# A change to a kernel

A Trainium2 kernel in raw Bass. Each change is traced through the code before it is run; then its result is given, and at the end why.

## The inputs

From the reference program:

~~~python
kernel_name = 'mk_adj_preln_d4_adj_r2_a666d0'
~~~

The reference program's inputs, by name, type and shape:

~~~text
x: float32 [4096, 128]
adj: float32 [4096, 4096]
L0_gnn_kernel: float32 [128, 128]
L0_gnn_bias: float32 [128]
L1_gnn_W1: float32 [128, 128]
L1_gnn_b1: float32 [128]
L1_gnn_W2: float32 [128, 128]
L1_gnn_b2: float32 [128]
L2_gnn_weight: float32 [3, 128, 128]
L2_gnn_bias: float32 [128]
L3_gnn_weight: float32 [128, 128]
~~~

## The kernel

This version passes the check below.

~~~python
from contextlib import ExitStack
import numpy as np
import concourse.bass as bass
from concourse import mybir
F32 = mybir.dt.float32
F32R = mybir.dt.float32r
ACT = mybir.ActivationFunctionType
ALU = mybir.AluOpType
N = 4096
P = 128
BANK = 512
SEG = 1024
SEGS = N // SEG
TILES = N // P
SUB = SEG // P
PRODUCTS = 6
EPS = 1e-5
WEIGHTS = 7
BIASES = 4
RESIDENT = [15, 31]
RAW = 5
SPLIT = 4
STREAMED = [j for j in range(TILES) if j not in RESIDENT]
LOADS = len(STREAMED) // RAW
assert len(STREAMED) % RAW == 0 and TILES % SPLIT == 0
SUMMED = {0: (4, 22, 24, 26, 29), 1: (20, 21, 23, 27, 30), 2: (1, 6, 10, 15, 19),
          4: (8, 13, 16, 18, 25, 28, 31), 5: (0, 2, 3, 5, 7, 9, 11, 12, 14, 17)}
SUMMED_BY_PE = (2, 5, 7, 11)
assert sorted(sum(SUMMED.values(), ())) == list(range(TILES))
START = -1
NORMED = (START, 0, 2, 4)
PLAIN = (1, 3)
NORM = [("center", 7), ("square", 11), ("variance", 14), ("weight", 14), ("deviation", 19),
        ("inverse_deviation", 20), ("scale", 20), ("split_high", 22), ("split_low", 23)]
WEIGHT_ONLY = [("evacuate", 4), ("weight", 7), ("split_high", 11), ("split_low", 12)]
STEPS = {
    0: [("evacuate", 4), ("residual", 5)] + NORM,
    1: WEIGHT_ONLY,
    2: [("evacuate", 4), ("residual", 5)] + NORM
       + [("diagonal", 21), ("broadcast", 24), ("normed", 29)],
    3: WEIGHT_ONLY,
    4: [("residual", 5)] + NORM,
    5: [("divide", 3)],
}
START_STEPS = [("center", 0), ("square", 1), ("variance", 3), ("weight", 3), ("deviation", 4),
               ("inverse_deviation", 5), ("scale", 5), ("split_high", 6), ("split_low", 7)]
OWN_STEPS = {
    2: [("degree", 26), ("keep_degree", 31)],
    5: [("merge", 16), ("degree", 20), ("inverse_degree", 25), ("spread_degree", 27),
        ("copy_degree", 31)],
}
def steps_after(p, q, j):
    first = isinstance(q, int)
    if p == 0 and first:
        quarter = j // SUB + 1
        steps = [(s, START, quarter) for s, at in START_STEPS if at == j % SUB and quarter < SEGS]
    else:
        kind, done = (p - 1, SEGS - 1) if first else (p, q - 1)
        steps = [(s, kind, done) for s, at in STEPS[kind] if at == j]
    return steps + [(s, p, q) for s, at in OWN_STEPS.get(p, []) if at == j]
def added_by_dve(p, first):
    return [j for j in SUMMED.get(p, ()) if first or p < PRODUCTS - 1 or j not in SUMMED_BY_PE]
def epilogues_before(kinds, kind):
    return SEGS * sum(k in kinds for k in range(START, kind))
def build(nc, adj_tiles, x_t, weights, biases, out_t):
    ctx = ExitStack()
    with ctx:
        def sbuf(name, shape, dtype=F32):
            return ctx.enter_context(nc.sbuf_tensor(name, shape, dtype))
        def psum(name, shape):
            return ctx.enter_context(nc.psum_tensor(name, shape, F32))
        def semaphore(name):
            return ctx.enter_context(nc.semaphore(name))
        g_high = [sbuf(f"g_high{i}", [P, N], F32R) for i in range(2)]
        g_low = [sbuf(f"g_low{i}", [P, N], F32R) for i in range(2)]
        x = sbuf("x", [P, N])
        h2 = sbuf("h2", [P, N])
        sums = sbuf("sums", [P, SEG])
        kept = sbuf("kept", [P, len(RESIDENT), N])
        raw = sbuf("raw", [P, RAW, SEG])
        a_high = sbuf("a_high", [P, SPLIT, SEG], F32R)
        a_low = sbuf("a_low", [P, SPLIT, SEG], F32R)
        scratch = sbuf("scratch", [P, SEG])
        squares = sbuf("squares", [P, SEG])
        h = sbuf("h", [P, SEG])
        w = sbuf("w", [P, WEIGHTS, P])
        w_next = sbuf("w_next", [P, 2, P])
        b = sbuf("b", [P, BIASES])
        identity = sbuf("identity", [P, P])
        identity_r = sbuf("identity_r", [P, P], F32R)
        centering = sbuf("centering", [P, P])
        ones = sbuf("ones", [P, P])
        average = sbuf("average", [P, 1])
        eps = sbuf("eps", [P, 1])
        std = sbuf("std", [P, SUB])
        rstd = sbuf("rstd", [P, SUB])
        degrees = sbuf("degrees", [P, SEGS * SUB])
        inverse = sbuf("inverse", [P, SUB])
        acc = psum("acc", [P, 2, SEG])
        centered = psum("centered", [P, SEG])
        g_psum = psum("g_psum", [P, SEG])
        raw_loaded = [semaphore(f"raw_loaded{i}") for i in range(RAW)]
        kept_loaded = [semaphore(f"kept_loaded{i}") for i in range(len(RESIDENT))]
        x_loaded = [semaphore(f"x_loaded{i}") for i in range(SEGS)]
        small_loaded = semaphore("small_loaded")
        zeroed = semaphore("zeroed")
        identity_made = semaphore("identity_made")
        constants_made = semaphore("constants_made")
        high_ready = semaphore("high_ready")
        low_ready = semaphore("low_ready")
        tile_added = semaphore("tile_added")
        tile_used = semaphore("tile_used")
        evacuated = semaphore("evacuated")
        x_ready = semaphore("x_ready")
        center_done = semaphore("center_done")
        square_ready = semaphore("square_ready")
        relu_ready = semaphore("relu_ready")
        variance_done = semaphore("variance_done")
        std_ready = semaphore("std_ready")
        rstd_ready = semaphore("rstd_ready")
        weight_done = semaphore("weight_done")
        scaled = semaphore("scaled")
        g_high_ready = semaphore("g_high_ready")
        g_ready = semaphore("g_ready")
        diagonal_ready = semaphore("diagonal_ready")
        broadcast_done = semaphore("broadcast_done")
        h2_ready = semaphore("h2_ready")
        h2_used = semaphore("h2_used")
        merged = semaphore("merged")
        degree_done = semaphore("degree_done")
        degree_kept = semaphore("degree_kept")
        degree_summed = semaphore("degree_summed")
        inverse_ready = semaphore("inverse_ready")
        inverse_diagonal = semaphore("inverse_diagonal")
        spread_done = semaphore("spread_done")
        spread_ready = semaphore("spread_ready")
        divided = semaphore("divided")
        out_ready = semaphore("out_ready")
        out_stored = semaphore("out_stored")
        W0, W1, W2, K0, K1, K2, W3 = (w[:, i, :] for i in range(7))
        TWICE_K2, K0_LESS_K2 = w_next[:, 0, :], w_next[:, 1, :]
        WEIGHT = {START: W0, 0: W1, 1: W2, 2: TWICE_K2, 3: identity[:], 4: W3}
        def columns(tensor, q, first=0, size=SEG):
            return tensor[:, bass.ds(q * SEG + first, size)]
        def each_sub(ap):
            return ap.rearrange("p (s f) -> p s f", s=SUB)
        def spread(column):
            return column.unsqueeze(2).broadcast_to([P, SUB, P])
        def tile_count(p, q, j):
            return (p * SEGS + q) * TILES + j + 1
        def added_count(p, q, j):
            if j < 0 and isinstance(q, int):
                p, q, j = p - 1, SEGS - 1, j + TILES
                first = False
            elif j < 0:
                later = sum(i > j + TILES for i in added_by_dve(p, False))
                assert later == sum(i > j + TILES for i in added_by_dve(p, True))
                return added_count(p, q, 0) - (0 in added_by_dve(p, False)) - later
            else:
                first = isinstance(q, int)
            before = sum(len(added_by_dve(i, True)) + (SEGS - 1) * len(added_by_dve(i, False))
                         for i in range(p))
            if not first:
                before += len(added_by_dve(p, True)) + (q - 1) * len(added_by_dve(p, False))
            return before + sum(i <= j for i in added_by_dve(p, first))
        def run_segments(engine, segment):
            for p in range(PRODUCTS):
                segment(p, 0)
                with engine.Fori(1, SEGS) as q:
                    segment(p, q)
        block = ctx.enter_context(nc.Block())
        @block.sync
        def _(sp):
            def segment(p, q):
                first = isinstance(q, int)
                for j in range(TILES):
                    source = adj_tiles[bass.ds(q * TILES + j, 1), :, :].rearrange("t p c -> (t p) c")
                    if j in RESIDENT:
                        if p == 0:
                            r = RESIDENT.index(j)
                            sp.dma_start(columns(kept[:, r, :], q), source).then_inc(kept_loaded[r], 16)
                        continue
                    k = STREAMED.index(j)
                    if p or not first or k >= RAW:
                        before = STREAMED[k - RAW] - (TILES if k < RAW else 0)
                        owner = p - 1 if k < RAW and first else p
                        owner_first = k >= RAW if first else False
                        if before % TILES in added_by_dve(owner, owner_first):
                            sp.wait_ge(tile_added, added_count(p, q, before))
                        else:
                            sp.wait_ge(low_ready, tile_count(p, q, before))
                    sp.dma_start(raw[:, k % RAW, :], source).then_inc(raw_loaded[k % RAW], 16)
            sp.dma_start(columns(x, 0), columns(x_t, 0)).then_inc(x_loaded[0], 16)
            run_segments(sp, segment)
        @block.gpsimd
        def _(pool):
            nc.gpsimd.memset(identity[:], 0.0).then_inc(zeroed, 1)
            pool.wait_ge(zeroed, 1)
            nc.gpsimd.affine_select(out=identity[:], in_=identity[:], compare_op=ALU.not_equal,
                                    fill=1.0, base=0, pattern=[[-1, P]],
                                    channel_multiplier=1).then_inc(identity_made, 1)
            with pool.Fori(0, SEGS) as q:
                pool.wait_ge(out_ready, q + 1)
                pool.dma_start(columns(out_t, q), columns(x, q)).then_inc(out_stored, 16)
                pool.wait_ge(out_stored, (q + 1) * 16)
        def tile_of(p, q, j):
            if j in RESIDENT:
                return kept[:, RESIDENT.index(j), bass.ds(q * SEG, SEG)]
            return raw[:, STREAMED.index(j) % RAW, :]
        @block.scalar
        def _(act):
            act.dma_start(w[:], weights).then_inc(small_loaded, 16)
            act.dma_start(b[:], biases).then_inc(small_loaded, 16)
            for q in range(1, SEGS):
                act.dma_start(columns(x, q), columns(x_t, q)).then_inc(x_loaded[q], 16)
            act.wait_ge(constants_made, 1)
            def evacuate(kind, q):
                act.wait_ge(tile_used, tile_count(kind, q, TILES - 1))
                y = acc[:, q % 2, :]
                if kind == 3:
                    step = nc.scalar.activation(h[:], y, ACT.Copy)
                else:
                    bias = b[:, kind:kind + 1]
                    step = nc.scalar.activation(h[:] if kind == 1 else scratch[:], y, ACT.Relu, bias=bias)
                step.then_inc(evacuated, 1)
            def square(kind, q):
                e = epilogues_before(NORMED, kind) + q
                act.wait_ge(center_done, e + 1)
                nc.scalar.activation(squares[:], centered[:], ACT.Square).then_inc(square_ready, 1)
                nc.scalar.activation(h[:], centered[:], ACT.Relu).then_inc(relu_ready, 1)
            def deviation(kind, q):
                e = epilogues_before(NORMED, kind) + q
                act.wait_ge(variance_done, e + 1)
                nc.scalar.activation(std[:], centered[:, 0:SUB], ACT.Sqrt,
                                     bias=eps[:]).then_inc(std_ready, 1)
            def split_high(kind, q):
                if kind in NORMED:
                    act.wait_ge(scaled, epilogues_before(NORMED, kind) + q + 1)
                    source = scratch
                else:
                    act.wait_ge(weight_done, (kind + 1) * SEGS + q + 1)
                    source = g_psum
                nc.scalar.activation(columns(g_high[(kind + 1) % 2], q), source[:],
                                     ACT.Copy).then_inc(g_high_ready, 1)
            def copy_degree(kind, q):
                act.wait_ge(spread_done, q + 1)
                nc.scalar.activation(squares[:], centered[:], ACT.Copy).then_inc(spread_ready, 1)
            steps = dict(evacuate=evacuate, square=square, deviation=deviation,
                         split_high=split_high, copy_degree=copy_degree)
            def segment(p, q):
                for j in range(TILES):
                    if j not in RESIDENT:
                        k = STREAMED.index(j)
                        act.wait_ge(raw_loaded[k % RAW], 16 * ((p * SEGS + q) * LOADS + k // RAW + 1))
                    elif p == 0:
                        act.wait_ge(kept_loaded[RESIDENT.index(j)], 16 * (q + 1))
                    if p or not isinstance(q, int) or j >= SPLIT:
                        act.wait_ge(tile_used, tile_count(p, q, j) - SPLIT)
                    nc.scalar.activation(a_high[:, j % SPLIT, :], tile_of(p, q, j),
                                         ACT.Copy).then_inc(high_ready, 1)
                    for step, kind, done in steps_after(p, q, j):
                        if step in steps:
                            steps[step](kind, done)
            for step, _ in START_STEPS:
                if step in steps:
                    steps[step](START, 0)
            run_segments(act, segment)
        @block.vector
        def _(dve):
            dve.wait_ge(identity_made, 1)
            dve.wait_ge(small_loaded, 32)
            nc.vector.memset(ones[:], 1.0)
            nc.vector.memset(average[:], 1.0 / P)
            nc.vector.memset(eps[:], EPS)
            nc.vector.tensor_copy(identity_r[:], identity[:])
            nc.vector.tensor_scalar(centering[:], identity[:], 1.0 / P, None, ALU.subtract)
            nc.vector.tensor_scalar(TWICE_K2, K2, 2.0, None, ALU.mult)
            nc.vector.tensor_tensor(K0_LESS_K2, K0, K2, ALU.subtract).then_inc(constants_made, 1)
            def residual(kind, q):
                if kind == 4:
                    dve.wait_ge(tile_used, tile_count(kind, q, TILES - 1))
                    step = nc.vector.scalar_tensor_tensor(columns(x, q), acc[:, q % 2, :], b[:, 3:4],
                                                          columns(x, q), ALU.add, ALU.add)
                else:
                    dve.wait_ge(evacuated, kind * SEGS + q + 1)
                    step = nc.vector.tensor_tensor(columns(x, q), columns(x, q), scratch[:], ALU.add)
                step.then_inc(x_ready, 1)
            def inverse_deviation(kind, q):
                e = epilogues_before(NORMED, kind) + q
                dve.wait_ge(std_ready, e + 1)
                nc.vector.reciprocal(rstd[:], std[:]).then_inc(rstd_ready, 1)
                dve.wait_ge(rstd_ready, e + 1)
            def scale(kind, q):
                dve.wait_ge(weight_done, (kind + 1) * SEGS + q + 1)
                nc.vector.tensor_tensor(each_sub(scratch[:]), each_sub(g_psum[:]), spread(rstd[:]),
                                        ALU.mult).then_inc(scaled, 1)
            def split_low(kind, q):
                dve.wait_ge(g_high_ready, (kind + 1) * SEGS + q + 1)
                source = scratch if kind in NORMED else g_psum
                nc.vector.tensor_tensor(columns(g_low[(kind + 1) % 2], q), source[:],
                                        columns(g_high[(kind + 1) % 2], q).bitcast(F32),
                                        ALU.subtract).then_inc(g_ready, 1)
            def diagonal(kind, q):
                nc.vector.tensor_tensor(each_sub(squares[:]),
                                        identity[:].unsqueeze(1).broadcast_to([P, SUB, P]),
                                        spread(rstd[:]), ALU.mult).then_inc(diagonal_ready, 1)
            def normed(kind, q):
                dve.wait_ge(broadcast_done, q + 1)
                nc.vector.tensor_tensor(columns(h2, q), h[:], centered[:], ALU.mult).then_inc(h2_ready, 1)
            def merge(p, q):
                if not isinstance(q, int):
                    dve.wait_ge(tile_used, tile_count(p, q, SUMMED_BY_PE[-1]))
                    dve.wait_ge(tile_added, added_count(p, q, dict(OWN_STEPS[5])["merge"]))
                    nc.vector.tensor_tensor(columns(h2, q), columns(h2, q), centered[:],
                                            ALU.add).then_inc(merged, 1)
            def keep_degree(p, q):
                dve.wait_ge(degree_done, q + 1)
                nc.vector.tensor_copy(degrees[:, bass.ds(q * SUB, SUB)],
                                      g_psum[:, 0:SUB]).then_inc(degree_kept, 1)
            def inverse_degree(p, q):
                dve.wait_ge(degree_done, SEGS + q + 1)
                nc.vector.tensor_tensor(inverse[:], degrees[:, bass.ds(q * SUB, SUB)],
                                        centered[:, 0:SUB], ALU.add).then_inc(degree_summed, 1)
                dve.wait_ge(degree_summed, q + 1)
                nc.vector.reciprocal(inverse[:], inverse[:]).then_inc(inverse_ready, 1)
                dve.wait_ge(inverse_ready, q + 1)
                nc.vector.tensor_tensor(each_sub(scratch[:]),
                                        identity[:].unsqueeze(1).broadcast_to([P, SUB, P]),
                                        spread(inverse[:]), ALU.mult).then_inc(inverse_diagonal, 1)
            def divide(p, q):
                dve.wait_ge(tile_used, tile_count(p, q, TILES - 1))
                dve.wait_ge(spread_ready, q + 1)
                nc.vector.tensor_tensor(scratch[:], acc[:, q % 2, :], squares[:],
                                        ALU.mult).then_inc(divided, 1)
                dve.wait_ge(divided, q + 1)
                nc.vector.tensor_tensor(columns(x, q), columns(x, q), scratch[:],
                                        ALU.add).then_inc(out_ready, 1)
            def add_tile(p, q, j):
                first = isinstance(q, int)
                mine = added_by_dve(p, first)
                if p in (0, 4) and j == mine[0]:
                    if p == 4:
                        dve.wait_ge(h2_used, q + 1)
                    step = nc.vector.tensor_copy(columns(h2, q), tile_of(p, q, j))
                else:
                    dve.wait_ge(tile_added, added_count(p, q, j) - 1)
                    if p == 5 and j == mine[-1] and not first:
                        dve.wait_ge(merged, q)
                    out = sums[:] if p in (2, 5) and j == mine[-1] else columns(h2, q)
                    step = nc.vector.tensor_tensor(out, columns(h2, q), tile_of(p, q, j), ALU.add)
                step.then_inc(tile_added, 1)
            steps = dict(residual=residual, inverse_deviation=inverse_deviation, scale=scale,
                         split_low=split_low, diagonal=diagonal, normed=normed, merge=merge,
                         keep_degree=keep_degree, inverse_degree=inverse_degree, divide=divide)
            def segment(p, q):
                for j in range(TILES):
                    dve.wait_ge(high_ready, tile_count(p, q, j))
                    nc.vector.tensor_tensor(a_low[:, j % SPLIT, :], tile_of(p, q, j),
                                            a_high[:, j % SPLIT, :].bitcast(F32),
                                            ALU.subtract).then_inc(low_ready, 1)
                    if j in added_by_dve(p, isinstance(q, int)):
                        add_tile(p, q, j)
                    for step, kind, done in steps_after(p, q, j):
                        if step in steps:
                            steps[step](kind, done)
            for step, _ in START_STEPS:
                if step in steps:
                    steps[step](START, 0)
            run_segments(dve, segment)
            divide(PRODUCTS - 1, SEGS - 1)
        @block.tensor
        def _(pe):
            pe.wait_ge(constants_made, 1)
            def halves(out, lhsT, rhs, start=True, stop=True):
                for s in range(0, SEG, BANK):
                    last = nc.tensor.matmul(out[:, s:s + BANK], lhsT, rhs(s), start=start, stop=stop)
                return last
            def center(kind, q):
                e = epilogues_before(NORMED, kind) + q
                if kind > START or q:
                    pe.wait_ge(std_ready, e)
                if kind == START:
                    pe.wait_ge(x_loaded[q], 16)
                else:
                    pe.wait_ge(x_ready, epilogues_before((0, 2, 4), kind) + q + 1)
                halves(centered, centering[:], lambda s: columns(x, q, s, BANK)).then_inc(center_done, 1)
            def variance(kind, q):
                e = epilogues_before(NORMED, kind) + q
                pe.wait_ge(square_ready, e + 1)
                pe.wait_ge(relu_ready, e + 1)
                for s in range(SUB):
                    last = nc.tensor.matmul(centered[:, s:s + 1], squares[:, s * P:s * P + P], average[:],
                                            start=True, stop=True)
                last.then_inc(variance_done, 1)
            def weight(kind, q):
                if kind in PLAIN:
                    pe.wait_ge(evacuated, kind * SEGS + q + 1)
                for s in range(SUB):
                    last = nc.tensor.matmul(g_psum[:, s * P:s * P + P], h[:, s * P:s * P + P],
                                            WEIGHT[kind], start=True, stop=True)
                last.then_inc(weight_done, 1)
            def broadcast(kind, q):
                pe.wait_ge(diagonal_ready, q + 1)
                halves(centered, ones[:], lambda s: squares[:, s:s + BANK]).then_inc(broadcast_done, 1)
            def degree(p, q):
                pe.wait_ge(tile_added, added_count(p, q, added_by_dve(p, False)[-1]))
                if p == 5 and isinstance(q, int):
                    pe.wait_ge(std_ready, SEGS * len(NORMED))
                out = g_psum if p == 2 else centered
                for s in range(SUB):
                    last = nc.tensor.matmul(out[:, s:s + 1], sums[:, s * P:s * P + P], ones[:, 0:1],
                                            start=True, stop=True)
                last.then_inc(degree_done, 1)
            def spread_degree(p, q):
                pe.wait_ge(inverse_diagonal, q + 1)
                halves(centered, ones[:], lambda s: scratch[:, s:s + BANK]).then_inc(spread_done, 1)
            steps = dict(center=center, variance=variance, weight=weight, broadcast=broadcast,
                         degree=degree, spread_degree=spread_degree)
            def segment(p, q):
                first = isinstance(q, int)
                y = acc[:, q % 2, :]
                for j in range(TILES):
                    if first and j % SUB == 0:
                        pe.wait_ge(g_ready, p * SEGS + j // SUB + 1)
                    high = g_high[p % 2][:, j * P:j * P + P]
                    low = g_low[p % 2][:, j * P:j * P + P]
                    pe.wait_ge(low_ready, tile_count(p, q, j))
                    for part, a, g in ((0, a_high, high), (1, a_low, high), (2, a_high, low)):
                        for s in range(0, SEG, BANK):
                            step = nc.tensor.matmul(
                                y[:, s:s + BANK], g, a[:, j % SPLIT, s:s + BANK],
                                start=j == 0 and part == 0, stop=j == TILES - 1 and part == 2)
                    if p == PRODUCTS - 1 and not first and j in SUMMED_BY_PE:
                        if j == SUMMED_BY_PE[0]:
                            pe.wait_ge(spread_ready, q)
                        for a in (a_high, a_low):
                            for s in range(0, SEG, BANK):
                                step = nc.tensor.matmul(
                                    centered[:, s:s + BANK], identity_r[:], a[:, j % SPLIT, s:s + BANK],
                                    start=j == SUMMED_BY_PE[0] and a is a_high,
                                    stop=j == SUMMED_BY_PE[-1] and a is a_low)
                    step.then_inc(tile_used, 1)
                    if p in (3, 4) and j == 1:
                        pe.wait_ge(h2_ready, q + 1)
                        step = halves(y, K1 if p == 3 else K0_LESS_K2,
                                      lambda s: columns(h2, q, s, BANK), start=False, stop=False)
                        if p == 4:
                            step.then_inc(h2_used, 1)
                    for step, kind, done in steps_after(p, q, j):
                        if step in steps:
                            steps[step](kind, done)
            for step, _ in START_STEPS:
                if step in steps:
                    steps[step](START, 0)
            run_segments(pe, segment)
def kernel(x, adj, L0_gnn_kernel, L0_gnn_bias, L1_gnn_W1, L1_gnn_b1, L1_gnn_W2, L1_gnn_b2,
           L2_gnn_weight, L2_gnn_bias, L3_gnn_weight):
    import concourse.bacc as bacc
    from concourse.bass_utils import run_bass_kernel_spmd
    nc = bacc.Bacc("TRN2", target_bir_lowering=False, num_devices=1)
    arrays = {}
    def give(name, array):
        arrays[name] = np.ascontiguousarray(array)
        return nc.dram_tensor(name, arrays[name].shape, F32, kind="ExternalInput").ap()
    tiles = np.asarray(adj).reshape(SEGS, SEG, TILES, P).transpose(0, 2, 3, 1)
    adj_tiles = give("adj_tiles", tiles.reshape(SEGS * TILES, P, SEG))
    x_t = give("x_t", np.asarray(x).T)
    chebyshev = np.asarray(L2_gnn_weight)
    matrices = [L0_gnn_kernel, L1_gnn_W1, L1_gnn_W2, chebyshev[0], chebyshev[1], chebyshev[2], L3_gnn_weight]
    weights = give("weights", np.stack([np.asarray(m) for m in matrices], axis=1))
    vectors = [L0_gnn_bias, L1_gnn_b1, L1_gnn_b2, L2_gnn_bias]
    biases = give("biases", np.stack([np.asarray(v) for v in vectors], axis=1))
    out_t = nc.dram_tensor("out_t", (P, N), F32, kind="ExternalOutput").ap()
    build(nc, adj_tiles, x_t, weights, biases, out_t)
    result = run_bass_kernel_spmd(nc, [arrays], core_ids=[0])
    return np.ascontiguousarray(result.results[0]["out_t"].T)
~~~

## The check

Each version is built for the chip and then run in the instruction-level simulator with its race detector on. The run must end, and the outputs must be finite and agree with the reference within bounds. A version can fail by a data race, a semaphore race, a deadlock, NaN or inf, wrong values, a read of memory that it has not written, or a refusal by the build. The simulator fills memory that was never written with NaN and refuses most reads of bytes that still belong to an earlier tile. The race detector takes semaphore waits and drains, with what follows from them, as order. Queue order serves between TensorE's matmuls and transposes, except in the row-tile case below; on another engine it does not order a compute instruction's write after an earlier compute instruction's read, whatever the distance. It also counts as data races, when nothing orders them, two engines on one PSUM bank and 32-partition quadrant, reads included; two matmuls from different row tiles of one tiling mode into one bank and quadrant; and two Pool instructions in which different Q7 cores both read or both write the same 16 partitions, the cores being counted from each operand's start partition. A wait on an engine's compute instruction covers its earlier compute instructions. Most reads of SBUF or PSUM bytes last written under another tensor's name are refused, padding included.

## Change 1, to the kernel above

~~~diff
--- before.py
+++ after.py
@@ -23,30 +23,32 @@
 STREAMED = [j for j in range(TILES) if j not in RESIDENT]
 LOADS = len(STREAMED) // RAW
 assert len(STREAMED) % RAW == 0 and TILES % SPLIT == 0
-SUMMED = {0: (4, 22, 24, 26, 29), 1: (20, 21, 23, 27, 30), 2: (1, 6, 10, 15, 19),
-          4: (8, 13, 16, 18, 25, 28, 31), 5: (0, 2, 3, 5, 7, 9, 11, 12, 14, 17)}
-SUMMED_BY_PE = (2, 5, 7, 11)
+SUMMED = {0: (1, 17, 20, 23, 26, 29), 1: (4, 21, 22, 27, 30), 2: (3, 9, 13, 24),
+          4: (7, 11, 15, 19, 25, 28, 31), 5: (0, 2, 5, 6, 8, 10, 12, 14, 16, 18)}
+SUMMED_BY_PE = (2, 6, 10, 12)
 assert sorted(sum(SUMMED.values(), ())) == list(range(TILES))
 START = -1
 NORMED = (START, 0, 2, 4)
 PLAIN = (1, 3)
-NORM = [("center", 7), ("square", 11), ("variance", 14), ("weight", 14), ("deviation", 19),
-        ("inverse_deviation", 20), ("scale", 20), ("split_high", 22), ("split_low", 23)]
+NORM = [("center", 7), ("square", 10), ("variance", 12), ("weight", 12), ("deviation", 17),
+        ("inverse_deviation", 17), ("scale", 19), ("scale_rest", 20), ("split_high", 21),
+        ("split_low", 22)]
 WEIGHT_ONLY = [("evacuate", 4), ("weight", 7), ("split_high", 11), ("split_low", 12)]
 STEPS = {
     0: [("evacuate", 4), ("residual", 5)] + NORM,
     1: WEIGHT_ONLY,
     2: [("evacuate", 4), ("residual", 5)] + NORM
-       + [("diagonal", 21), ("broadcast", 24), ("normed", 29)],
+       + [("diagonal", 18), ("broadcast", 23), ("normed", 28)],
     3: WEIGHT_ONLY,
     4: [("residual", 5)] + NORM,
     5: [("divide", 3)],
 }
-START_STEPS = [("center", 0), ("square", 1), ("variance", 3), ("weight", 3), ("deviation", 4),
-               ("inverse_deviation", 5), ("scale", 5), ("split_high", 6), ("split_low", 7)]
+START_STEPS = [("center", 0), ("square", 1), ("variance", 2), ("weight", 2), ("deviation", 3),
+               ("inverse_deviation", 4), ("scale", 5), ("scale_rest", 5), ("split_high", 6),
+               ("split_low", 7)]
 OWN_STEPS = {
     2: [("degree", 26), ("keep_degree", 31)],
-    5: [("merge", 16), ("degree", 20), ("inverse_degree", 25), ("spread_degree", 27),
+    5: [("merge", 17), ("degree", 22), ("inverse_degree", 27), ("spread_degree", 29),
         ("copy_degree", 31)],
 }
 def steps_after(p, q, j):
@@ -233,9 +235,17 @@
                 act.wait_ge(variance_done, e + 1)
                 nc.scalar.activation(std[:], centered[:, 0:SUB], ACT.Sqrt,
                                      bias=eps[:]).then_inc(std_ready, 1)
+            def scale(kind, q, subs=range(SUB // 2)):
+                act.wait_ge(weight_done, (kind + 1) * SEGS + q + 1)
+                act.wait_ge(rstd_ready, epilogues_before(NORMED, kind) + q + 1)
+                for s in subs:
+                    nc.scalar.activation(each_sub(scratch[:])[:, s, :], each_sub(g_psum[:])[:, s, :],
+                                         ACT.Copy, scale=rstd[:, s:s + 1]).then_inc(scaled, 1)
+            def scale_rest(kind, q):
+                scale(kind, q, range(SUB // 2, SUB))
             def split_high(kind, q):
                 if kind in NORMED:
-                    act.wait_ge(scaled, epilogues_before(NORMED, kind) + q + 1)
+                    act.wait_ge(scaled, SUB * (epilogues_before(NORMED, kind) + q + 1))
                     source = scratch
                 else:
                     act.wait_ge(weight_done, (kind + 1) * SEGS + q + 1)
@@ -245,8 +255,8 @@
             def copy_degree(kind, q):
                 act.wait_ge(spread_done, q + 1)
                 nc.scalar.activation(squares[:], centered[:], ACT.Copy).then_inc(spread_ready, 1)
-            steps = dict(evacuate=evacuate, square=square, deviation=deviation,
-                         split_high=split_high, copy_degree=copy_degree)
+            steps = dict(evacuate=evacuate, square=square, deviation=deviation, scale=scale,
+                         scale_rest=scale_rest,                         split_high=split_high, copy_degree=copy_degree)
             def segment(p, q):
                 for j in range(TILES):
                     if j not in RESIDENT:
@@ -290,10 +300,6 @@
                 dve.wait_ge(std_ready, e + 1)
                 nc.vector.reciprocal(rstd[:], std[:]).then_inc(rstd_ready, 1)
                 dve.wait_ge(rstd_ready, e + 1)
-            def scale(kind, q):
-                dve.wait_ge(weight_done, (kind + 1) * SEGS + q + 1)
-                nc.vector.tensor_tensor(each_sub(scratch[:]), each_sub(g_psum[:]), spread(rstd[:]),
-                                        ALU.mult).then_inc(scaled, 1)
             def split_low(kind, q):
                 dve.wait_ge(g_high_ready, (kind + 1) * SEGS + q + 1)
                 source = scratch if kind in NORMED else g_psum
@@ -349,8 +355,7 @@
                     out = sums[:] if p in (2, 5) and j == mine[-1] else columns(h2, q)
                     step = nc.vector.tensor_tensor(out, columns(h2, q), tile_of(p, q, j), ALU.add)
                 step.then_inc(tile_added, 1)
-            steps = dict(residual=residual, inverse_deviation=inverse_deviation, scale=scale,
-                         split_low=split_low, diagonal=diagonal, normed=normed, merge=merge,
+            steps = dict(residual=residual, inverse_deviation=inverse_deviation, split_low=split_low, diagonal=diagonal, normed=normed, merge=merge,
                          keep_degree=keep_degree, inverse_degree=inverse_degree, divide=divide)
             def segment(p, q):
                 for j in range(TILES):
~~~

### Trace

1. Hunks in order.
- `SUMMED` and `SUMMED_BY_PE`: reassigns which adjacency tiles feed the degree sum. It touches `h2`, `sums`, `centered`, `tile_added`, `raw` release counts.
- `NORM`, `STEPS[2]`, `START_STEPS`, `OWN_STEPS`: moves steps to other tile indices and adds `scale_rest`.
- ACT `scale`/`scale_rest`: eight `ACT.Copy` activations, PSUM `g_psum` to `scratch`, per-partition scale `rstd`, each incrementing `scaled`.
- ACT `split_high`: waits for `SUB` counts per epilogue.
- ACT and DVE step tables; the DVE `scale` and its `weight_done` wait are removed.

2. Tile assignment. The lists hold 6+5+4+7+10 = 32 tiles and together give 0..31, so the assertion holds. In p=5 the later segments use DVE tiles 0, 5, 8, 14, 16, 18 and PE tiles 2, 6, 10, 12.
For `added_count` with j<0, the last five streamed tiles are 26..30. In p=5 no summed tile exceeds 18, so `later` is 0 in both forms. In the other products both forms are the same list. The assertion closes this.

3. Raw slot release. Does SP wait for the last reader? For a summed tile it waits `tile_added`; for others `low_ready`. DVE issues `a_low` before `add_tile`, and `a_low` waited `high_ready`, so ACT's read is covered too. In p=5, q≥1, tiles 2, 6, 10, 12 are absent from `added_by_dve(5, False)` and SP waits `low_ready`, which is right since PE reads `a_high`/`a_low`. `owner_first` takes the form of the current segment, and the borderline tiles 26..30 are the same in both forms.

4. `merge` at 17. It waits `tile_used` through tile 12 and `tile_added` counting i≤17, that is 0, 5, 8, 14, 16, all issued earlier by DVE. Tile 18 then waits `merged` ≥ q and writes `sums`. The PE group into `centered` starts at tile 2 after `spread_ready` ≥ q and stops at tile 12. PE writes `centered` again in `degree` at 22, after `tile_added` for tile 18, which DVE issues behind `merge`. No bank overlap remains.

5. (5,0): `centered` is shared by kind 4's last norm and the degree. The norm runs center 7, variance 12, deviation 17; `degree` at 22 waits `std_ready` ≥ 16, the sixteenth deviation. `inverse_degree` at 27 writes `scratch`; does it collide with ACT's new writes or `split_high`'s read? DVE passed `split_low` at 22, which waited `g_high_ready`, and that ACT instruction follows all eight scales. Closed.

6. New ACT `scale`, operands. Input `each_sub(g_psum[:])[:, s, :]` is [128,128] fp32 in PSUM, output SBUF fp32, scale `rstd[:, s:s+1]` is [128,1]. The Trainium skill states that an ACTIVATE computes func(scale·in+bias), with scale an immediate or a [128,1] pointer operand, and that ScalarE reads PSUM. The arithmetic matches the old product: column s of `rstd` multiplies sub-block s.

7. Reads before writes. `weight_done` ≥ (kind+1)·4+q+1 covers the PE writes of `g_psum`. `rstd_ready` ≥ e+1 covers the reciprocal: for START q=0 it is 1, for kind 0 q=0 it is 5, for kind 4 q=3 it is 16. DVE increments once per epilogue in the same order.

8. `scratch` overwritten by ACT. Could DVE still be reading it? In START quarter 1, the earlier reader is quarter 0's `split_low`; the reciprocal for quarter 1 follows that on DVE, so `rstd_ready` ≥ 2 covers it. In kinds 0 and 2 `residual` at 5 reads `scratch` before the reciprocal at 17; the same wait covers it. ACT's own earlier `split_high` read is ordered through `g_high_ready`, DVE and `rstd_ready`. ACT's own `evacuate` write goes through `evacuated` to DVE and back the same way.

9. `split_high` reading ACT's own writes. Issue order alone would not do; the wait `scaled` ≥ 8·(e+1) covers it: 8 for the first, 40 for kind 0 q=0, 128 at the end. Four increments come from each of the two halves, so neither half alone meets it.

10. `rstd` and `std` reuse. The next reciprocal writes `rstd` while ACT may be reading it? DVE passes `split_low`, waiting `g_high_ready`, before the next reciprocal. The next `deviation` writes `std` after DVE's read: ACT waited `rstd_ready` in `scale`, replacing what the DVE `scaled` wait gave.

11. `g_psum` overwritten by PE. `weight` at START quarter q+1 waits `square_ready` and `relu_ready`, ACT instructions behind the prior scales. `degree` of p=2 at 26 has waited `low_ready` for tile 26, issued by DVE after `split_low` at 22, hence after the ACT reads at 19 and 20. `keep_degree` at 31 reads the bank; the next `weight` at 12 of the next segment sits behind `low_ready` of tile 12. ACT's next read follows that through `weight_done`. With `acc` four banks, `centered` two and `g_psum` two, nothing else shares these banks.

12. `diagonal` at 18, `broadcast` 23, `normed` 28. DVE writes `squares` after `std_ready`, whose ACT instruction waited `variance_done`, so PE's reads are over. `rstd` is covered by DVE's own `rstd_ready` wait. PE writes `centered` at 23 after `diagonal_ready`, past the deviation read. `normed` waits `broadcast_done`; the following `center` at 7 is behind `low_ready`. In (3,0), `normed` overwrites `h2` column block 3, whose last read was the add at (2,3) tile 24; PE's `degree` waited that `tile_added` and `broadcast_done` carries it to DVE.

13. `h2` elsewhere. p=4's first tile is now 7, after `h2_used` from PE at tile 1. p=0's copy at tile 1 is the first write; every later add waits on the preceding count.

14. Deadlock check. The waits in a norm run PE 7, ACT 10, PE 12, ACT 17, DVE 17, ACT 19, 20, 21, DVE 22, and PE tile 24 in a first segment needs the fourth `g_ready`. ACT at tile j needs `tile_used` only through j−4, so ACT 21 needs PE tile 17. DVE 17 stops for ACT 17, which needs PE 12, already fed by DVE 12. In START, center 0, square 1, variance 2, deviation 3, reciprocal 4, scale 5, split 6 and 7 finish before PE tile 8. In p=5, degree 22, DVE 27, PE 29, ACT 31 also runs forward.

15. Weighing. No fault was found. The riskiest access is ACT's write of `scratch` where DVE was the writer before; `act.wait_ge(rstd_ready, epilogues_before(NORMED, kind) + q + 1)` closes it, with `scaled` times `SUB` closing the read. The remaining doubt is a builder rule on `Copy` with a pointer scale. The forecast is that the version passes.

Verdict before the run: it passes the check (chance of passing: 88 in 100).

### Result

The version passed the check.

## Why change 1 passed

A near version deadlocked:

~~~text
DeadlockException: Deadlock detected!
simulate(): machine quiescent with 18 timeline(s) still parked — deadlock:
  Core 0: DVE waits for an instruction of its own.
  The program has branches, so an instruction said to be still to come may never run.
  Core 0: DVE is stuck at I-6075 (TensorTensor, kernel.py:356): merged (Sem135) is 0 and must be >= 1. DVE I-6088 (TensorTensor, kernel.py:320) would add 1, but comes 6 instructions after this wait, on the same engine.
  Core 0: PL is stuck at I-10047 (FusedRegOps, just before kernel.py:206): out_ready (Sem144) is 1 and must be >= 2. DVE I-5986 (TensorTensor, kernel.py:342) adds 1 on each 
~~~

From that version to this one:

~~~diff
--- before.py
+++ after.py
@@ -26,5 +26,5 @@
 SUMMED = {0: (1, 17, 20, 23, 26, 29), 1: (4, 21, 22, 27, 30), 2: (3, 9, 13, 24),
           4: (7, 11, 15, 19, 25, 28, 31), 5: (0, 2, 5, 6, 8, 10, 12, 14, 16, 18)}
-SUMMED_BY_PE = (2, 6, 10, 14)
+SUMMED_BY_PE = (2, 6, 10, 12)
 assert sorted(sum(SUMMED.values(), ())) == list(range(TILES))
 START = -1
@@ -49,5 +49,5 @@
 OWN_STEPS = {
     2: [("degree", 26), ("keep_degree", 31)],
-    5: [("merge", 20), ("degree", 22), ("inverse_degree", 27), ("spread_degree", 29),
+    5: [("merge", 17), ("degree", 22), ("inverse_degree", 27), ("spread_degree", 29),
         ("copy_degree", 31)],
 }
~~~

The place most easily broken is `merge` in product 5. In the segments with `q` from 1 to 3, the last tile that DVE adds is 18, and its add first runs `dve.wait_ge(merged, q)`. The only increment of `merged` is in `merge`, also on DVE. So `merge` must be issued before tile 18, and `("merge", 17)` does that.

Its own waits can then be met: `tile_used` through tile 12, and `tile_added` for tiles 0, 5, 8, 14 and 16, all of which DVE issued earlier.

The near version had `("merge", 20)`. DVE reached tile 18 in the segment with `q` = 1 and parked at I-6075 with `merged` 0, needing 1. I-6088, which would add it, comes 6 instructions later on the same engine. Pool then waited for `out_ready` 2, with only the first output made. The message names the pair.

The deciding rule is in the code and the message: an engine cannot pass a wait that only its own later instruction meets. The Trainium skill's PSUM page agrees, calling the VectorE queue strict FIFO. The kernel before change 1 kept the order with `merge` at 16 and last tile 17.

The trace in hindsight. Step 4 decided it: it puts `merge` at 17 and has tile 18 wait for `merged` afterwards. Step 14's deadlock check leaves `merge` out, so step 4 alone carries that point.

Step 3 is false where it says "`owner_first` takes the form of the current segment". With `first` true and `k < RAW` it is `False`, the form of the preceding product's later segments. This is harmless, as tiles 26 to 30 count the same in both forms.

The pass settles step 15's doubt about `Copy` with a pointer scale for the build and simulator; a chip run is not shown.

To carry over. When a change moves a step that increments a semaphore, or the tile whose add waits for it, and both are on one engine, check that the increment is still issued before the wait in every segment.
